# A change to a kernel

A Trainium2 kernel in Tile for eight cores. Each change is traced through the code before it is run; then its result is given, and at the end why.

## The inputs

From the reference program:

~~~python
kernel_name = 'mk_seq_preln_d1_jaxref_r8_cb44a8'
~~~

The reference program's inputs, by name, type and shape, before any split over the cores:

~~~text
L0_attn_x: bfloat16 [4, 1024, 128]
L0_attn_Wq: bfloat16 [128, 128]
L0_attn_bq: bfloat16 [128]
L0_attn_Wk: bfloat16 [128, 128]
L0_attn_bk: bfloat16 [128]
L0_attn_Wv: bfloat16 [128, 128]
L0_attn_bv: bfloat16 [128]
L0_attn_Wo: bfloat16 [128, 128]
L0_attn_bo: bfloat16 [128]
L0_attn_m: bfloat16 [16]
L0_ffn_router_w: bfloat16 [16, 128]
L0_ffn_gate_up_proj: bfloat16 [16, 128, 256]
L0_ffn_down_proj: bfloat16 [16, 128, 128]
L0_ffn_shared_gate_w: bfloat16 [512, 128]
L0_ffn_shared_up_w: bfloat16 [512, 128]
L0_ffn_shared_down_w: bfloat16 [128, 512]
~~~

## The kernel

This version passes the check below.

~~~python
import math
import ml_dtypes
import numpy as np
import concourse.bass as bass
from concourse import mybir
from concourse.libnrt import PhysicalAddress, logical_to_physical_core_id
from concourse.replica_groups import get_dma_mask_from_physical
F32 = mybir.dt.float32
BF16 = mybir.dt.bfloat16
FP16 = mybir.dt.float16
I16 = mybir.dt.int16
I32 = mybir.dt.int32
AF = mybir.ActivationFunctionType
ALU = mybir.AluOpType
AX = mybir.AxisListType
POOL = mybir.EngineType.Pool
CAP = 72
NE = 16
SCL = float(2 ** 36)
HLN = 18.0 * math.log(2.0)
def input_shard_spec():
    return {"L0_attn_x": (("core_a", "core_b"), "hbm", None)}
def _consts():
    i = np.arange(128)
    blk = (i[:, None] // 8 == i[None, :] // 8).astype(np.float64)
    upper = 1.0 * (i[:, None] < i[None, :]) - 8192.0 * np.eye(128)
    ones = np.ones((128, 128))
    iota_e = np.tile(512.0 * np.arange(16.0), (128, 4))
    first = np.concatenate([np.eye(128), np.eye(128) - 1.0 / 128.0], axis=1)
    rest = np.concatenate([blk, upper, ones, iota_e, ones / 128.0], axis=1)
    return first.astype(ml_dtypes.bfloat16), rest.astype(ml_dtypes.bfloat16)
def _slotcodes():
    p = np.arange(128)[:, None]
    c = np.arange(8)[None, :]
    main = 512 * (2 * c + p // 64) + p % 64
    extra = 512 * (p // 8) + 64 + p % 8
    return (np.concatenate([main, extra], axis=1) - 8192).astype(np.float32)
def kernel(tc, ins, outs):
    nc = tc.nc
    ET = mybir.EngineType
    with (
        tc.sbuf_pool(name="w", bufs=1) as wp,
        tc.sbuf_pool(name="s", bufs=1) as sp,
        tc.sbuf_pool(name="rot", bufs=3) as rp,
        tc.psum_pool(name="ps", bufs=6) as pp,
        tc.psum_pool(name="pf", bufs=1) as pf,
        tc.manual_schedule(engines={ET.PE, ET.Activation, ET.DVE, ET.SP, ET.Pool}),
    ):
        _emit(tc, ins, outs, wp, sp, rp, pp, pf)
def _emit(tc, ins, outs, wp, sp, rp, pp, pf):
    nc = tc.nc
    ET = mybir.EngineType
    x = ins["L0_attn_x"]
    out = outs[0]
    g = [list(range(8))]
    kw = dict(start=False, stop=True, skip_group_check=True)
    k0 = dict(start=True, stop=False, skip_group_check=True)
    def J(j, w=128):
        return slice(j * w, j * w + w)
    def row(n):
        return ins[n][:].rearrange("(o f) -> o f", o=1)
    def ps(dt=F32):
        return pp.tile([128, 512 if dt == F32 else 1024], dt, name="ps")
    def v4(t):
        return t[:].rearrange("p (a b) -> p a b", a=4)
    c1, c2 = _consts()
    cstA = wp.tile([128, 256], BF16, name="cstA")
    ident, cen = cstA[:, 0:128], cstA[:, 128:256]
    xt = sp.tile([128, 4, 128], BF16, name="xt")
    cst = wp.tile([128, c2.shape[1]], BF16, name="cst")
    wkqv = wp.tile([128, 3, 128], BF16, name="wkqv")
    bkqv = wp.tile([128, 3, 128], BF16, name="bkqv")
    brow = wp.tile([128, 128], BF16, name="brow")
    mrow = wp.tile([128, 16], BF16, name="mrow")
    wo = wp.tile([128, 128], BF16, name="wo")
    rw = wp.tile([16, 128], BF16, name="rw")
    sg = wp.tile([128, 4, 128], BF16, name="sg")
    su = wp.tile([128, 4, 128], BF16, name="su")
    sd = wp.tile([128, 512], BF16, name="sd")
    wgu = [wp.tile([128, 8, 256], BF16, name=f"wgu{h}") for h in range(2)]
    wd = wp.tile([128, NE, 128], BF16, name="wd")
    scode = wp.tile([128, 9], F32, name="scode")
    nc.sync.dma_start(out=xt[:], in_=x[0].rearrange("(p j) f -> p j f", j=4))
    nc.scalar.dma_start(out=cstA[:], in_=nc.inline_tensor(c1, name="ctab")[:])
    nc.sync.dma_start(out=wkqv[:, 0, :], in_=ins["L0_attn_Wk"][:, :])
    nc.sync.dma_start(out=wkqv[:, 1, :], in_=ins["L0_attn_Wq"][:, :])
    nc.scalar.dma_start(out=bkqv[:, 0, :], in_=row("L0_attn_bk").broadcast_to([128, 128]))
    nc.sync.dma_start(out=wkqv[:, 2, :], in_=ins["L0_attn_Wv"][:, :])
    nc.scalar.preload_act_table_set("natural_log_exp_and_others")
    nc.sync.dma_start(out=bkqv[:, 2, :], in_=row("L0_attn_bv").broadcast_to([128, 128]))
    nc.sync.dma_start(out=bkqv[:, 1, :], in_=row("L0_attn_bq").broadcast_to([128, 128]))
    nc.gpsimd.dma_start(out=mrow[:], in_=row("L0_attn_m").broadcast_to([128, 16]))
    nc.gpsimd.dma_start(out=wo[:], in_=ins["L0_attn_Wo"][:, :])
    nc.gpsimd.dma_start(out=rw[:], in_=ins["L0_ffn_router_w"][:, :])
    nc.gpsimd.dma_start(out=brow[:], in_=row("L0_attn_bo").broadcast_to([128, 128]))
    nc.gpsimd.dma_start(out=scode[:], in_=nc.inline_tensor(_slotcodes(), name="stab")[:])
    nc.sync.dma_start(out=cst[:], in_=nc.inline_tensor(c2, name="ctab2")[:])
    nc.sync.dma_start(out=sd[:], in_=ins["L0_ffn_shared_down_w"][:, :])
    nc.sync.dma_start(out=sg[:], in_=ins["L0_ffn_shared_gate_w"][:, :].rearrange("(p c) h -> p c h", c=4))
    nc.sync.dma_start(out=su[:], in_=ins["L0_ffn_shared_up_w"][:, :].rearrange("(p c) h -> p c h", c=4))
    blk, upper, ones = (cst[:, J(i)] for i in range(3))
    irow, avg = cst[:, 384:448], cst[:, 448:576]
    pid = nc.sync.partition_id()
    dmy = wp.tile([128, 128], BF16, name="dmy")
    nc.vector.memset(dmy[:], 0.0)
    eps = wp.tile([128, 4], F32, name="eps")
    for i, v in enumerate((1e-5, 1e-19, HLN, 0.0)):
        nc.vector.memset(eps[:, i:i + 1], v)
    recv = sp.tile([128, 2, 8, 256], BF16, name="recv")
    srecv = sp.tile([128, 128], FP16, name="srecv")
    fins = [pf.tile([128, 512], F32, name="fina"), pf.tile([128, 512], F32, name="finb")]
    def fin(j):
        return fins[j % 2][:, J(j // 2)]
    def warm(n, w=4):
        for _ in range(n):
            nc.tensor.matmul(fins[0][:, 0:w * 128].rearrange("p (a b) -> p a b", a=w), lhsT=dmy[:],
                             rhs=dmy[:].unsqueeze(1).broadcast_to([128, w, 128]), start=True, stop=True)
    def hold(b, n, w=3):
        for _ in range(n):
            nc.tensor.matmul(fins[b][:, 0:w * 128].rearrange("p (a b) -> p a b", a=w), lhsT=dmy[:],
                             rhs=dmy[:].unsqueeze(1).broadcast_to([128, w, 128]), **kw)
    warm(6)
    p_xT = ps(BF16)
    for j in range(4):
        nc.tensor.transpose(p_xT[:, J(j)], xt[:, j, :], ident)
    xT = sp.tile([128, 512], BF16, name="xT")
    p_cw = ps()
    cw = wp.tile([128, 384], FP16, name="cw")
    nc.tensor.matmul(p_cw[:, 0:128], lhsT=cen, rhs=wkqv[:, 0, :], **k0)
    p_cw2 = ps()
    nc.tensor.matmul(p_cw2[:, 0:128], lhsT=cen, rhs=wkqv[:, 1, :], **k0)
    st6 = sp.tile([128, 4, 6], F32, name="st6")
    mv = sp.tile([128, 4, 2], F32, name="mv")
    for j in range(4):
        nc.vector.bn_stats(out=st6[:, j, :], in_=xt[:, j, :])
    for j in range(4):
        nc.vector.bn_aggr(out=mv[:, j, :], in_=st6[:, j, :])
    lnv = sp.tile([128, 4], F32, name="lnv")
    std = sp.tile([128, 4], F32, name="std")
    rs1 = sp.tile([128, 4], F32, name="rs1")
    nc.vector.tensor_copy(out=xT[:], in_=p_xT[:, 0:512])
    nc.scalar.activation(lnv[:], mv[:, :, 1], AF.Ln, bias=eps[:, 0:1])
    nc.scalar.copy(cw[:, 0:128], p_cw[:, 0:128])
    nc.scalar.activation(std[:], lnv[:], AF.Exp, scale=0.5, bias=eps[:, 3:4])
    em = sp.tile([128, 16], F32, name="em")
    nc.gpsimd.tensor_scalar(out=em[:], in0=mrow[:], scalar1=-1.0, scalar2=80.0, op0=ALU.mult, op1=ALU.min)
    nc.scalar.activation(em[:], em[:], AF.Exp, bias=eps[:, 3:4])
    nc.gpsimd.tensor_scalar(out=em[:], in0=em[:], scalar1=1.0, scalar2=None, op0=ALU.add)
    nc.scalar.activation(rs1[:], lnv[:], AF.Exp, scale=-0.5, bias=eps[:, 3:4])
    dgs = sp.tile([128, 4, 128], FP16, name="dgs")
    for j in range(4):
        nc.vector.tensor_scalar(out=dgs[:, j, :], in0=ident, scalar1=std[:, j:j + 1], scalar2=None, op0=ALU.mult)
    nc.vector.reciprocal(out=em[:], in_=em[:])
    p_v, p_k, p_q = ps(), ps(), ps()
    ss = sp.tile([128, 4, 16], F32, name="ss")
    sq = sp.tile([128, 4, 16, 8], F32, name="sq")
    rk = sp.tile([128, 4, 16], F32, name="rk")
    kn = sp.tile([128, 4, 128], FP16, name="kn")
    vv = sp.tile([128, 4, 128], FP16, name="vv")
    woT = wp.tile([128, 144], BF16, name="woT")
    rhl = wp.tile([128, 2, 16], BF16, name="rhl")
    boc = wp.tile([128, 1], BF16, name="boc")
    wox = wp.tile([128, 144], FP16, name="wox")
    box = wp.tile([128, 144], FP16, name="box")
    def proj_w(p, i):
        for j in range(4):
            nc.tensor.matmul(p[:, J(j)], lhsT=xT[:, J(j)], rhs=cw[:, J(i)], start=(j == 0), stop=False, skip_group_check=True)
    def proj_b(p, i):
        for j in range(4):
            nc.tensor.matmul(p[:, J(j)], lhsT=dgs[:, j, :], rhs=bkqv[:, i, :], **kw)
    warm(1, 2)
    proj_w(p_k, 0)
    nc.tensor.matmul(p_cw2[:, 128:256], lhsT=cen, rhs=wkqv[:, 2, :], **kw)
    nc.scalar.copy(cw[:, 128:384], p_cw2[:, 0:256])
    rs12 = sp.tile([128, 4], F32, name="rs12")
    nc.gpsimd.tensor_scalar(out=rs12[:], in0=rs1[:], scalar1=1e12, scalar2=None, op0=ALU.mult)
    dgr = sp.tile([128, 4, 128], FP16, name="dgr")
    for j in range(4):
        nc.gpsimd.tensor_scalar(out=dgr[:, j, :], in0=ident, scalar1=rs1[:, j:j + 1], scalar2=64.0, op0=ALU.mult, op1=ALU.mult)
    proj_b(p_k, 0)
    for h in range(2):
        nc.scalar.activation(sq[:, J(h, 2)].rearrange("p a b c -> p (a b c)"), p_k[:, J(h, 256)], AF.Square)
    dgf = dgs[:].rearrange("p a b -> p (a b)")
    nc.tensor.matmul(p_q[:], lhsT=cw[:, J(1)], rhs=xT[:], **k0)
    nc.tensor.matmul(p_q[:], lhsT=bkqv[:, 1, :], rhs=dgf, **kw)
    sqq = sp.tile([128, 512], BF16, name="sqq")
    nc.scalar.activation(sqq[:], p_q[:], AF.Square)
    proj_w(p_v, 2)
    proj_b(p_v, 2)
    p_t = ps(BF16)
    nc.tensor.transpose(p_t[:, 0:128], wo[:], ident)
    nc.tensor.transpose(p_t[:, 128:144], rw[:], ident[0:16, 0:16])
    for h in range(2):
        nc.vector.tensor_reduce(out=ss[:, J(h, 2)], in_=sq[:, J(h, 2)], axis=AX.X, op=ALU.add)
    nc.scalar.activation(rk[:], ss[:], AF.Ln, scale=SCL, bias=eps[:, 1:2])
    nc.vector.tensor_copy(out=woT[:], in_=p_t[:, 0:144])
    nc.scalar.activation(rk[:], rk[:], AF.Exp, scale=-0.5, bias=eps[:, 2:3])
    nc.scalar.activation(em[:], em[:], AF.Exp, scale=-math.log(1024.0), bias=eps[:, 3:4])
    em8 = sp.tile([128, 16, 8], FP16, name="em8")
    nc.gpsimd.tensor_copy(out=em8[:], in_=em[:].unsqueeze(2).broadcast_to([128, 16, 8]))
    p_ss = fins[1]
    nc.tensor.matmul(p_ss[:], lhsT=blk, rhs=sqq[:], start=True, stop=True)
    p_r, p_t2 = ps(), ps(BF16)
    for i, src in enumerate((sg, su)):
        for c in range(4):
            nc.tensor.transpose(p_t2[:, (4 * i + c) * 128:(4 * i + c + 1) * 128], src[:, c, :], ident)
    nc.tensor.matmul(p_r[:, 0:16], lhsT=cen, rhs=woT[:, 128:144], **k0)
    nc.tensor.matmul(p_r[:, 16:17], lhsT=brow[:], rhs=avg[:, 0:1], **kw)
    nc.tensor.matmul(p_r[:, 20:21], lhsT=em8[:].rearrange("p a b -> p (a b)"), rhs=avg[:, 0:1], **kw)
    for h in range(2):
        nc.vector.tensor_tensor(out=vv[:, J(h, 2)], in0=p_v[:, J(h, 256)].rearrange("p (a b) -> p a b", a=2),
                                in1=rs1[:, J(h, 2)].unsqueeze(2).broadcast_to([128, 2, 128]), op=ALU.mult)
    nc.vector.tensor_tensor(out=rk[:], in0=rk[:], in1=rs12[:].unsqueeze(2).broadcast_to([128, 4, 16]), op=ALU.min)
    rq = sp.tile([128, 512], F32, name="rq")
    nc.scalar.activation(rq[:], p_ss[:], AF.Ln, scale=SCL, bias=eps[:, 1:2])
    nc.scalar.activation(rq[:], rq[:], AF.Exp, scale=-0.5, bias=eps[:, 2:3])
    for h in range(2):
        nc.vector.tensor_tensor(
            out=kn[:, J(h, 2)].rearrange("p a (b c) -> p a b c", c=8),
            in0=p_k[:, J(h, 256)].rearrange("p (a b c) -> p a b c", a=2, c=8),
            in1=rk[:, J(h, 2)].unsqueeze(3).broadcast_to([128, 2, 16, 8]), op=ALU.mult)
    sdv = sd[:].rearrange("p (f c) -> p c f", c=4)
    for c in range(4):
        nc.tensor.transpose(p_t[:, 512 + c * 128:640 + c * 128], sdv[:, c, :], ident)
    sdT = wp.tile([128, 512], BF16, name="sdT")
    nc.scalar.copy(sdT[:], p_t[:, 512:1024])
    p_s = ps()
    for j in range(4):
        nc.tensor.matmul(p_s[:, 0:128], lhsT=vv[:, j, :], rhs=kn[:, j, :], start=(j == 0), stop=(j == 3), skip_group_check=True)
    p_sb = fins[0]
    nc.tensor.matmul(p_sb[:], lhsT=ones, rhs=dgr[:].rearrange("p a b -> p (a b)"), start=True, stop=True)
    msc = sp.tile([128, 1], F32, name="msc")
    nc.vector.tensor_copy(out=msc[:], in_=p_r[:, 20:21])
    nc.vector.tensor_copy(out=rhl[:, 0], in_=p_r[:, 0:16])
    nc.vector.tensor_copy(out=boc[:], in_=p_r[:, 16:17])
    nc.vector.tensor_tensor(out=rhl[:, 1], in0=p_r[:, 0:16], in1=rhl[:, 0], op=ALU.subtract)
    sT = sp.tile([128, 128], FP16, name="sT")
    nc.vector.scalar_tensor_tensor(out=sT[:], in0=p_s[:, 0:128], scalar=msc[:], in1=blk, op0=ALU.mult, op1=ALU.mult)
    with tc.collective(replica_groups=g, shared_outs=[srecv[:]], sems=1, alternate_barrier_sems=True) as cc:
        for arm in tc.SwitchCoreId([POOL], n=128):
            rank = arm.logical % 8
            src = int(arm) % 128
            dst = logical_to_physical_core_id(arm.logical - rank + (rank ^ 1))
            pa = PhysicalAddress.from_phys(dst, node_id=arm.node_id_4)
            mask = get_dma_mask_from_physical(src_phys=src, dst_phys=dst)
            cc.remote_dma(srecv[:], sT[:], remote_sem=cc.sems[0], pid=pa.pnc, routing_id=pa.rid,
                          dma_engine_mask=mask)
            smask = get_dma_mask_from_physical(src_phys=dst, dst_phys=src)
            cc.wait_inc(cc.sems[0], bin(smask).count("1"), acquire=[srecv[:]])
    iota = wp.tile([128, NE, CAP], I16, name="iota")
    nc.gpsimd.iota(iota[:], pattern=[[512, NE], [1, CAP]], base=-8192, channel_multiplier=0)
    nc.vector.memset(wgu[0][0:1, 0, 0:1], 0.0)
    for h in range(2):
        e0 = slice(8 * h, 8 * h + 8)
        nc.sync.dma_start(out=wgu[h][:], in_=ins["L0_ffn_gate_up_proj"][e0].rearrange("e h f -> h e f"))
    nc.sync.dma_start(out=wd[:], in_=ins["L0_ffn_down_proj"][:].rearrange("e f h -> f e h"))
    nc.vector.scalar_tensor_tensor(out=rq[:], in0=p_sb[:], scalar=1e12 / 64.0, in1=rq[:], op0=ALU.mult, op1=ALU.min)
    qn = sp.tile([128, 512], FP16, name="qn")
    nc.vector.tensor_tensor(out=qn[:], in0=p_q[:], in1=rq[:], op=ALU.mult)
    p_w = ps()
    bocb = boc[:].broadcast_to([128, 128])
    nc.tensor.matmul(p_w[:, 0:128], lhsT=woT[:, 0:128], rhs=cen, **k0)
    for i in range(2):
        nc.tensor.matmul(p_w[:, 128:144], lhsT=woT[:, 0:128], rhs=rhl[:, i], **kw)
    nc.tensor.matmul(p_w[:, 144:272], lhsT=bocb, rhs=cen, **kw)
    for i in range(2):
        nc.tensor.matmul(p_w[:, 272:288], lhsT=bocb, rhs=rhl[:, i], **kw)
    nc.scalar.copy(wox[:], p_w[:, 0:144])
    nc.scalar.copy(box[:], p_w[:, 144:288])
    sgT = wp.tile([128, 512], BF16, name="sgT")
    suT = wp.tile([128, 512], BF16, name="suT")
    p_c, p_l, p_xc, p_cb, p_M = ps(), ps(), ps(), ps(), ps()
    l4 = p_l[:, 0:64].rearrange("p (a b) -> p a b", a=4)
    def x1c(j):
        return p_xc[:, J(j)] if j < 3 else fins[1][:, J(j)]
    nc.tensor.matmul(fins[1][:, 0:256].rearrange("p (a b) -> p a b", a=2), lhsT=avg,
                     rhs=brow[:].unsqueeze(1).broadcast_to([128, 2, 128]), **k0)
    for j in range(4):
        nc.tensor.matmul(x1c(j), lhsT=xT[:, J(j)], rhs=cen, start=(j == 0), stop=False, skip_group_check=True)
    for j in (1, 3):
        nc.tensor.matmul(fin(j), lhsT=xT[:, J(j)], rhs=ident, **kw)
    nc.tensor.matmul(fins[0][:, 0:256].rearrange("p (a b) -> p a b", a=2), lhsT=avg,
                     rhs=brow[:].unsqueeze(1).broadcast_to([128, 2, 128]), **k0)
    for j in (0, 2):
        nc.tensor.matmul(fin(j), lhsT=xT[:, J(j)], rhs=ident, **kw)
    for i, lt in enumerate((sT, srecv)):
        nc.tensor.matmul(p_M[:, 0:144], lhsT=lt[:], rhs=wox[:], start=(i == 0), stop=(i == 1), skip_group_check=True)
        nc.tensor.matmul(p_M[:, 144:272], lhsT=lt[:], rhs=wo[:], **kw)
    mm = sp.tile([128, 272], FP16, name="mm")
    nc.scalar.copy(sgT[:], p_t2[:, 0:512])
    nc.scalar.copy(mm[:, 0:144], p_M[:, 0:144])
    nc.scalar.copy(mm[:, 144:272], p_M[:, 144:272])
    nc.scalar.copy(suT[:], p_t2[:, 512:1024])
    for j in range(4):
        for i in range(2):
            nc.tensor.matmul(l4[:, j], lhsT=xT[:, J(j)], rhs=rhl[:, i], start=(i + j == 0), stop=False, skip_group_check=True)
    nc.tensor.matmul(l4, lhsT=avg, rhs=box[:, 128:144].unsqueeze(1).broadcast_to([128, 4, 16]), **kw)
    for t, n in ((p_xc[:, 0:384], 3), (fins[1][:, 384:512], 1)):
        nc.tensor.matmul(t.rearrange("p (a b) -> p a b", a=n), lhsT=avg,
                         rhs=box[:, 0:128].unsqueeze(1).broadcast_to([128, n, 128]), **kw)
    for j in range(4):
        nc.tensor.matmul(l4[:, j], lhsT=qn[:, J(j)], rhs=mm[:, 128:144], **kw)
    def residual(j):
        nc.tensor.matmul(fin(j), lhsT=qn[:, J(j)], rhs=mm[:, 144:272], **kw)
    for j in range(4):
        if j == 3:
            residual(1)
            residual(3)
        nc.tensor.matmul(x1c(j), lhsT=qn[:, J(j)], rhs=mm[:, 0:128], **kw)
    nc.tensor.matmul(p_c[:, 0:64], lhsT=avg, rhs=irow, **k0)
    def b16(t):
        return t[:].unsqueeze(2).broadcast_to([128, 4, 16])
    mx = sp.tile([128, 4], F32, name="mx")
    nc.vector.tensor_reduce(out=mx[:], in_=l4, axis=AX.X, op=ALU.max)
    ohr = sp.tile([128, 4, 16], BF16, name="ohr")
    nc.vector.tensor_tensor(out=ohr[:], in0=l4, in1=b16(mx), op=ALU.is_ge)
    nc.tensor.matmul(p_c[:, 0:64], lhsT=upper, rhs=ohr[:].rearrange("p a b -> p (a b)"), **kw)
    for j in range(3):
        nb = 3 - j
        nc.tensor.matmul(p_c[:, 16 * (j + 1):64].rearrange("p (a b) -> p a b", a=nb), lhsT=ones,
                         rhs=ohr[:, j:j + 1, :].broadcast_to([128, nb, 16]), **kw)
    for j in range(4):
        nc.tensor.matmul(p_l[:, 64:80], lhsT=ones, rhs=ohr[:, j, :], **kw)
    residual(0)
    residual(2)
    hold(0, 4)
    var2 = sp.tile([128, 4, 2], F32, name="var2")
    st2 = sp.tile([128, 6], F32, name="st2")
    for j in range(3):
        sq2 = sp.tile([128, 128], BF16, name=f"sq2{j}")
        nc.scalar.activation(sq2[:], x1c(j), AF.Square, scale=128.0 ** -0.5, accum_out=var2[:, j, 1:2])
    nc.vector.bn_stats(out=st2[:], in_=x1c(3))
    nc.vector.bn_aggr(out=var2[:, 3, :], in_=st2[:])
    rs2 = sp.tile([128, 4], F32, name="rs2")
    nc.scalar.activation(rs2[:], var2[:, :, 1], AF.Ln, bias=eps[:, 0:1])
    nc.scalar.activation(rs2[:], rs2[:], AF.Exp, scale=-0.5, bias=eps[:, 3:4])
    xc = sp.tile([128, 4, 128], BF16, name="xc")
    code = sp.tile([128, 4], F32, name="code")
    nc.vector.tensor_reduce(out=code[:], in_=p_c[:, 0:64].rearrange("p (a b) -> p a b", a=4), axis=AX.X, op=ALU.min)
    most = sp.tile([1, 1], I32, name="most")
    nc.vector.tensor_reduce(out=most[:], in_=p_l[0:1, 64:80], axis=AX.X, op=ALU.max)
    pt = sp.tile([128, 4, NE * CAP], BF16, name="pt")
    iof = iota[:].rearrange("p a b -> p (a b)")
    xcs = sp.tile([128, 4, 128], BF16, name="xcs")
    z = sp.tile([128, 4], F32, name="z")
    codeh = sp.tile([128, 2, 4], FP16, name="codeh")
    def build_p(j):
        nc.vector.tensor_scalar(out=pt[:, j, :], in0=iof, scalar1=code[:, j:j + 1], scalar2=None, op0=ALU.is_equal)
    def build_x(j):
        nc.vector.tensor_scalar(out=xcs[:, j, :], in0=xc[:, j, :], scalar1=z[:, j:j + 1], scalar2=None, op0=ALU.mult)
    build_p(0)
    nc.vector.tensor_copy(out=codeh[:, 0], in_=code[:])
    nc.vector.scalar_tensor_tensor(out=z[:], in0=mx[:], scalar=-1.0, in1=rs2[:], op0=ALU.mult, op1=ALU.mult)
    nc.scalar.activation(z[:], z[:], AF.Exp, bias=eps[:, 3:4])
    for j in range(4):
        nc.scalar.activation(xc[:, j, :], x1c(j), AF.Copy, scale=rs2[:, j:j + 1])
    nc.vector.tensor_tensor(out=codeh[:, 1], in0=code[:], in1=codeh[:, 0], op=ALU.subtract)
    nc.vector.tensor_scalar(out=z[:], in0=z[:], scalar1=3e38, scalar2=1.0, op0=ALU.min, op1=ALU.add)
    nc.vector.reciprocal(out=z[:], in_=z[:])
    build_x(0)
    for j in range(1, 4):
        build_p(j)
        build_x(j)
    for j in range(4):
        for i in range(2):
            nc.tensor.matmul(p_cb[:, J(j)], lhsT=codeh[:, i, j:j + 1].broadcast_to([128, 128]), rhs=ident,
                             start=(i + j == 0), stop=(i + j == 4), skip_group_check=True)
    cb = sp.tile([128, 512], I16, name="cb")
    x2T = sp.tile([128, 512], BF16, name="x2T")
    groups = [(0, 6), (6, 12), (12, 16)]
    shg = {}
    def shared_mm(c):
        pg, pu = ps(), ps()
        nc.tensor.matmul(pg[:], lhsT=sgT[:, J(c)], rhs=x2T[:], start=True, stop=True)
        nc.tensor.matmul(pu[:], lhsT=suT[:, J(c)], rhs=x2T[:], start=True, stop=True)
        shg[c] = (pg, pu)
    def shared_silu(c):
        pg, pu = shg[c]
        sl = rp.tile([128, 512], BF16, name="sl")
        nc.scalar.activation(sl[:], pg[:], AF.Silu)
        shg[c] = (sl, pu)
    def shared_mul(c):
        sl, pu = shg[c]
        av = rp.tile([128, 512], BF16, name="av")
        nc.vector.tensor_tensor(out=av[:], in0=sl[:], in1=pu[:], op=ALU.mult)
        shg[c] = av
    def shared_down(c, js=range(4)):
        for j in js:
            nc.tensor.matmul(fin(j), lhsT=shg[c][:, J(j)], rhs=sdT[:, J(c)], **kw)
    pds = {}
    def dispatch(gi, js):
        a, b = groups[gi]
        n = (b - a) * CAP
        if gi not in pds:
            pds[gi] = ps()
        for j in js:
            nc.tensor.matmul(pds[gi][:, 0:n], lhsT=xcs[:, j, :], rhs=pt[:, j, a * CAP:b * CAP], start=(j == 0), stop=(j == 3))
    xds = {}
    def xdcopy(gi, eng):
        a, b = groups[gi]
        n = (b - a) * CAP
        xd = rp.tile([128, 432], BF16, name="xd")
        if eng == 0:
            nc.scalar.copy(xd[:, 0:n], pds[gi][:, 0:n])
        else:
            nc.vector.tensor_copy(out=xd[:, 0:n], in_=pds[gi][:, 0:n])
        xds[gi] = xd
    rg = {}
    def routed_mm(gi):
        a, b = groups[gi]
        pg, pu = ps(), ps()
        for e in range(a, b):
            s = slice((e - a) * CAP, (e - a + 1) * CAP)
            nc.tensor.matmul(pg[:, s], lhsT=wgu[e // 8][:, e % 8, 0:128], rhs=xds[gi][:, s], start=True, stop=True)
            nc.tensor.matmul(pu[:, s], lhsT=wgu[e // 8][:, e % 8, 128:256], rhs=xds[gi][:, s], start=True, stop=True)
        rg[gi] = (pg, pu)
    ar = sp.tile([128, NE, CAP], BF16, name="ar")
    def routed_silu(gi):
        a, b = groups[gi]
        n = (b - a) * CAP
        pg, pu = rg[gi]
        sl = rp.tile([128, 512], BF16, name="rsl")
        nc.scalar.activation(sl[:, 0:n], pg[:, 0:n], AF.Silu)
        rg[gi] = (sl, pu)
    def routed_mul(gi):
        a, b = groups[gi]
        ne = b - a
        n = ne * CAP
        sl, pu = rg[gi]
        sl3 = sl[:, 0:n].rearrange("p (e s) -> p e s", s=CAP)
        pu3 = pu[:, 0:n].rearrange("p (e s) -> p e s", s=CAP)
        nc.vector.tensor_tensor(out=ar[:, a:b, :], in0=sl3, in1=pu3, op=ALU.mult)
    ys = {}
    def routed_down(gi):
        a, b = groups[gi]
        py = ps()
        for i in range(b - a):
            e = a + i
            nc.tensor.matmul(py[64 * (e % 2):64 * (e % 2) + 64, J(i // 2)], lhsT=ar[:, e, 0:64], rhs=wd[:, e, :],
                             start=True, stop=True)
        ys[gi] = py
    def ycopy(gi):
        a, b = groups[gi]
        yy = rp.tile([128, 384], BF16, name="yy")
        n = (b - a) * 64
        nc.scalar.copy(yy[:, 0:n], ys[gi][:, 0:n])
        ys[gi] = yy
    def extra_down():
        p_y = ps()
        for e in range(NE):
            nc.tensor.matmul(p_y[:, 8 * e:8 * e + 8], lhsT=wd[:, e, :], rhs=ar[:, e, 64:72], start=(e == 0),
                             stop=(e == NE - 1), skip_group_check=True)
        yx = sp.tile([128, 128], BF16, name="yx")
        nc.scalar.copy(yx[:], p_y[:, 0:128])
        return yx
    def extra_turn(yx):
        p_y = ps(BF16)
        nc.tensor.transpose(p_y[:, 0:128], yx[:], ident)
        ye = sp.tile([128, 128], BF16, name="ye")
        nc.scalar.copy(ye[:], p_y[:, 0:128])
        return ye
    pc = sp.tile([128, 9, 512], BF16, name="pc")
    def combine_mat(c):
        eng = nc.gpsimd if c >= 5 else nc.vector
        eng.tensor_scalar(out=pc[:, c, :], in0=cb[:], scalar1=scode[:, c:c + 1], scalar2=None, op0=ALU.is_equal)
    def combine(gi, js=range(4)):
        a, b = groups[gi]
        for i in range((b - a) // 2):
            for j in js:
                nc.tensor.matmul(fin(j), lhsT=pc[:, a // 2 + i, J(j)], rhs=ys[gi][:, J(i)], **kw)
    nc.scalar.preload_act_table_set("silu_and_others")
    p_x2 = ps()
    worst = nc.values_load(most[:], engines=[ET.PE, ET.Activation, ET.Pool], min_val=0, max_val=512,
                           skip_runtime_bounds_check_because="a count of 512 tokens")
    with tc.If(worst > CAP, preferred_fallthrough_block=False):
        for j in range(4):
            nc.tensor.matmul(p_x2[:, J(j)], lhsT=xcs[:, j, :], rhs=ident, start=True, stop=True)
        xsT = sp.tile([128, 512], BF16, name="xsT")
        nc.scalar.copy(xsT[:], p_x2[:])
        cbx = sp.tile([128, 512], F32, name="cbx")
        nc.scalar.copy(cbx[:], p_cb[:])
        m1 = sp.tile([128, 512], F32, name="m1")
        m2 = sp.tile([128, 512], F32, name="m2")
        m3 = sp.tile([128, 512], BF16, name="m3")
        slx = sp.tile([128, 512], BF16, name="slx")
        upx = sp.tile([128, 512], BF16, name="upx")
        for e in range(NE):
            lo = 512.0 * e - 8192.0
            for h in range(2):
                t = J(h, 256)
                for i in range(2):
                    nc.tensor.matmul(p_x2[:, J(i, 256)], lhsT=wgu[e // 8][:, e % 8, J(i)], rhs=xsT[:, t], start=True, stop=True)
                nc.scalar.activation(slx[:, t], p_x2[:, 0:256], AF.Silu)
                nc.scalar.copy(upx[:, t], p_x2[:, 256:512])
            nc.gpsimd.tensor_scalar(out=m1[:], in0=cbx[:], scalar1=lo + CAP, scalar2=None, op0=ALU.is_ge)
            nc.gpsimd.tensor_scalar(out=m2[:], in0=cbx[:], scalar1=lo + 512.0, scalar2=None, op0=ALU.is_lt)
            nc.gpsimd.tensor_tensor(out=m1[:], in0=m1[:], in1=m2[:], op=ALU.mult)
            nc.gpsimd.tensor_tensor(out=m2[:], in0=slx[:], in1=upx[:], op=ALU.mult)
            nc.gpsimd.tensor_tensor(out=m3[:], in0=m1[:], in1=m2[:], op=ALU.mult)
            for j in range(4):
                nc.tensor.matmul(fin(j), lhsT=m3[:, J(j)], rhs=wd[:, e, :], **kw)
    for gi in range(3):
        dispatch(gi, [0])
    for j in range(4):
        nc.tensor.matmul(p_x2[:, J(j)], lhsT=xc[:, j, :], rhs=ident, start=True, stop=True)
    nc.scalar.copy(x2T[:], p_x2[:, 0:512])
    nc.scalar.copy(cb[:], p_cb[:])
    for c in range(5, 9):
        combine_mat(c)
    for gi in range(3):
        dispatch(gi, [1])
    for gi in range(3):
        dispatch(gi, [2])
    shared_mm(0)
    shared_silu(0)
    combine_mat(0)
    combine_mat(1)
    for gi in range(3):
        dispatch(gi, [3])
    xdcopy(0, 0)
    xdcopy(1, 1)
    xdcopy(2, 0)
    shared_mm(1)
    shared_mul(0)
    shared_silu(1)
    routed_mm(0)
    routed_silu(0)
    shared_mul(1)
    routed_mm(1)
    routed_silu(1)
    shared_down(0)
    routed_mul(0)
    routed_mm(2)
    routed_silu(2)
    routed_mul(1)
    routed_mul(2)
    shared_mm(2)
    shared_silu(2)
    for gi in range(3):
        routed_down(gi)
    ycopy(0)
    combine_mat(2)
    shared_mul(2)
    shared_mm(3)
    ycopy(1)
    shared_silu(3)
    combine_mat(3)
    combine_mat(4)
    yx = extra_down()
    ycopy(2)
    shared_mul(3)
    combine(0, [0, 1, 2])
    ye = extra_turn(yx)
    ob = sp.tile([128, 4, 128], BF16, name="ob")
    def finish(j, eng):
        nc.tensor.matmul(fin(j), lhsT=pc[:, 8, J(j)], rhs=ye[:], **kw)
        shared_down(3, [j])
        if eng == 0:
            nc.vector.tensor_copy(out=ob[:, j, :], in_=fin(j))
        else:
            nc.scalar.copy(ob[:, j, :], fin(j))
    def prep(j):
        shared_down(1, [j])
        combine(1, [j])
        shared_down(2, [j])
        combine(2, [j])
    prep(0)
    finish(0, 0)
    prep(1)
    finish(1, 1)
    for j in range(2, 4):
        if j == 3:
            combine(0, [j])
        prep(j)
        finish(j, j % 2)
    with tc.collective(replica_groups=g, shared_outs=[recv[:]], sems=4, alternate_barrier_sems=True) as cc:
        for arm in tc.SwitchCoreId([POOL], n=128):
            rank = arm.logical % 8
            base = arm.logical - rank
            me = int(arm) % 128
            p0 = logical_to_physical_core_id(base)
            if rank == 0:
                cc.wait_entry_barrier(synchronizes=[recv[:]])
                tot = 0
                for r in range(1, 8):
                    s = logical_to_physical_core_id(base + r)
                    tot += bin(get_dma_mask_from_physical(src_phys=s, dst_phys=p0)).count("1")
                for j in range(4):
                    cc.wait_inc(cc.sems[j], tot, acquire=[recv[:, j // 2]])
            else:
                pa = PhysicalAddress.from_phys(p0, node_id=arm.node_id_4)
                for j in range(4):
                    cc.remote_dma(recv[:, j // 2, rank, J(j % 2)], ob[:, j], remote_sem=cc.sems[j], pid=pa.pnc, routing_id=pa.rid,
                                  dma_engine_mask=get_dma_mask_from_physical(src_phys=me, dst_phys=p0))
    of = out[:, :, :].rearrange("b (h p c j) f -> p c (b h) (j f)", h=2, c=2, j=2)
    with tc.If(pid < 1):
        for c in range(2):
            nc.sync.dma_start(out=of[:, c, 0], in_=ob[:, 2 * c:2 * c + 2].rearrange("p a b -> p (a b)"))
            nc.sync.dma_start(out=of[:, c, 1:8], in_=recv[:, c, 1:8])
~~~

## The check

Each version is built for the chip and then run in the instruction-level simulator with its race detector on. The run must end, and the outputs must be finite and agree with the reference within bounds. A version can fail by a data race, a semaphore race, a deadlock, NaN or inf, wrong values, a read of memory that it has not written, or a refusal by the build. The simulator fills memory that was never written with NaN and refuses most reads of bytes that still belong to an earlier tile. Tile gives a tile its slot at its first write; tiles of one tag take their slots in the order in which the code first writes them, while other ready work may be reordered; a deadlock over slots is found when the kernel is built.

## Change 1, to the kernel above

~~~diff
--- before.py
+++ after.py
@@ -279,10 +279,6 @@
         nc.tensor.matmul(x1c(j), lhsT=xT[:, J(j)], rhs=cen, start=(j == 0), stop=False, skip_group_check=True)
     for j in (1, 3):
         nc.tensor.matmul(fin(j), lhsT=xT[:, J(j)], rhs=ident, **kw)
-    nc.tensor.matmul(fins[0][:, 0:256].rearrange("p (a b) -> p a b", a=2), lhsT=avg,
-                     rhs=brow[:].unsqueeze(1).broadcast_to([128, 2, 128]), **k0)
-    for j in (0, 2):
-        nc.tensor.matmul(fin(j), lhsT=xT[:, J(j)], rhs=ident, **kw)
     for i, lt in enumerate((sT, srecv)):
         nc.tensor.matmul(p_M[:, 0:144], lhsT=lt[:], rhs=wox[:], start=(i == 0), stop=(i == 1), skip_group_check=True)
         nc.tensor.matmul(p_M[:, 144:272], lhsT=lt[:], rhs=wo[:], **kw)
@@ -308,6 +304,10 @@
             residual(3)
         nc.tensor.matmul(x1c(j), lhsT=qn[:, J(j)], rhs=mm[:, 0:128], **kw)
     nc.tensor.matmul(p_c[:, 0:64], lhsT=avg, rhs=irow, **k0)
+    nc.tensor.matmul(fins[0][:, 0:256].rearrange("p (a b) -> p a b", a=2), lhsT=avg,
+                     rhs=brow[:].unsqueeze(1).broadcast_to([128, 2, 128]), **k0)
+    for j in (0, 2):
+        nc.tensor.matmul(fin(j), lhsT=xT[:, J(j)], rhs=ident, **kw)
     def b16(t):
         return t[:].unsqueeze(2).broadcast_to([128, 4, 16])
     mx = sp.tile([128, 4], F32, name="mx")
@@ -479,24 +479,21 @@
         nc.scalar.copy(xsT[:], p_x2[:])
         cbx = sp.tile([128, 512], F32, name="cbx")
         nc.scalar.copy(cbx[:], p_cb[:])
-        m1 = sp.tile([128, 512], F32, name="m1")
-        m2 = sp.tile([128, 512], F32, name="m2")
-        m3 = sp.tile([128, 512], BF16, name="m3")
-        slx = sp.tile([128, 512], BF16, name="slx")
-        upx = sp.tile([128, 512], BF16, name="upx")
         for e in range(NE):
             lo = 512.0 * e - 8192.0
+            xm = rp.tile([128, 512], BF16, name="xm")
+            m3 = rp.tile([128, 512], BF16, name="m3")
+            slx = rp.tile([128, 512], BF16, name="slx")
+            upx = rp.tile([128, 512], BF16, name="upx")
+            nc.gpsimd.scalar_tensor_tensor(out=xm[:], in0=cbx[:], scalar=lo + CAP, in1=xsT[:], op0=ALU.is_ge, op1=ALU.mult)
+            nc.gpsimd.scalar_tensor_tensor(out=xm[:], in0=cbx[:], scalar=lo + 512.0, in1=xm[:], op0=ALU.is_lt, op1=ALU.mult)
             for h in range(2):
                 t = J(h, 256)
                 for i in range(2):
-                    nc.tensor.matmul(p_x2[:, J(i, 256)], lhsT=wgu[e // 8][:, e % 8, J(i)], rhs=xsT[:, t], start=True, stop=True)
+                    nc.tensor.matmul(p_x2[:, J(i, 256)], lhsT=wgu[e // 8][:, e % 8, J(i)], rhs=xm[:, t], start=True, stop=True)
                 nc.scalar.activation(slx[:, t], p_x2[:, 0:256], AF.Silu)
                 nc.scalar.copy(upx[:, t], p_x2[:, 256:512])
-            nc.gpsimd.tensor_scalar(out=m1[:], in0=cbx[:], scalar1=lo + CAP, scalar2=None, op0=ALU.is_ge)
-            nc.gpsimd.tensor_scalar(out=m2[:], in0=cbx[:], scalar1=lo + 512.0, scalar2=None, op0=ALU.is_lt)
-            nc.gpsimd.tensor_tensor(out=m1[:], in0=m1[:], in1=m2[:], op=ALU.mult)
-            nc.gpsimd.tensor_tensor(out=m2[:], in0=slx[:], in1=upx[:], op=ALU.mult)
-            nc.gpsimd.tensor_tensor(out=m3[:], in0=m1[:], in1=m2[:], op=ALU.mult)
+            nc.gpsimd.tensor_tensor(out=m3[:], in0=slx[:], in1=upx[:], op=ALU.mult)
             for j in range(4):
                 nc.tensor.matmul(fin(j), lhsT=m3[:, J(j)], rhs=wd[:, e, :], **kw)
     for gi in range(3):
~~~

### Trace

1. Inventory, in diff order.
 - Hunk 1 takes out of the early PE stream the `fins[0][:, 0:256]` bias matmul (`**k0`) and the two `fin(j)` identity matmuls for j in (0, 2).
 - Hunk 2 puts the same three matmuls back after `nc.tensor.matmul(p_c[:, 0:64], lhsT=avg, rhs=irow, **k0)`. The bank is that of `fina`, columns 0:256.
 - Hunk 3, inside `tc.If(worst > CAP)`, drops `m1`, `m2` and the single `m3`, `slx`, `upx` of pool `sp`. Each of the 16 trips now takes `xm`, `m3`, `slx`, `upx` from `rp` (bufs=3). Masking moves from the activations to the input, by two `nc.gpsimd.scalar_tensor_tensor` calls, and the matmul's `rhs` changes from `xsT` to `xm`.

2. Moved start flag: does a `start=True` matmul now clear live sums? `fin(j)` is `fins[j % 2][:, J(j // 2)]`, so j=0 is `fins[0]` 0:128 and j=2 is `fins[0]` 128:256. Between the old and the new place PE writes `p_M`, `l4`, `p_xc`, `fins[1]` 384:512, `residual(1)`, `residual(3)` and `p_c`. The two residuals land in `fins[1]` 0:128 and 128:256. Nothing in that stretch writes `fins[0]`. The first accumulations into it after the moved matmuls, `residual(0)` and `residual(2)`, stand after the `p_l` counts, hence after the new place. The Trainium skill's PSUM page states that `first_mm` clears bits over the whole 2 KiB bank and that matmuls complete in program order. Bits are therefore cleared once, the bias overwrites 0:256, then identity, residual and later terms add.

3. Columns 256:384 of `fins[0]`: `hold(0, 4)` has w=3 and writes 0:384 without start. In 0:256 it adds zeros from `dmy`; in 256:384 the bits are clear after the k0, so the first trip overwrites with zero and later trips add zero. No later `fin` reads those columns. Here the moved code still precedes `hold`.

4. The earlier owner of the bank: `p_sb = fins[0]` is written by the `ones` x `dgr` matmul and read by DVE in `nc.vector.scalar_tensor_tensor(out=rq[:], in0=p_sb[:], ...)`. Does the move lose the wait between that read and the k0 write? Both go through the same tile `fina`, and the write stands after the read in the code at the old place and at the new one, so Tile records the write-after-read at either. In addition, `qn` is made from `rq`, and the `l4` matmuls with `lhsT=qn[:, J(j)]` now run on PE before the k0. The read is long finished, so no bank conflict on `fins[0]` arises.

5. Could the new position make a waiting cycle? The three matmuls need `brow`, `avg`, `xT`, `ident`, all produced early and independent of `mx` or `ohr`. No pool slot is taken. The cycle question is empty here.

6. Neighbours on PE: before them is the `p_c` k0, after them `p_c` with `ohr`. Different bank, and `p_c`'s open group is untouched because `fins[0]` has its own bank (pp 6 + pf 2 = 8 banks).

7. New operands of the branch. `xm` is BF16 [128, 512], `cbx` F32 [128, 512], `xsT` BF16 [128, 512], all SBUF, so the rule that GpSimd cannot touch PSUM is kept: `cbx` and `xsT` are ACT copies of `p_cb` and `p_x2`. The operands share start partition 0 and shape. The form `scalar_tensor_tensor` appears in the passing code only on the Vector engine; the Trainium skill does not say whether Pool takes it. No printed line refuses it, but it remains an open risk of the build.

8. Arithmetic for e=0: lo = -8192, bounds -8120 and -7680. First op: `(cbx >= -8120) * xsT`; second: `(cbx < -7680) * xm`, in place. A token outside gives zero columns, so gate and up are 0, Silu(0)*0 = 0 and `m3` is 0. A token inside gives the same product as before, since multiplying by 1.0 changes nothing in BF16. e=8 uses lo = -4096 with `wgu[1]` index 0; e=15 has lo = -512, bounds -440 and 0. The old `m1*m2` product gated the same set. Does the token axis match? `p_cb` is code broadcast over partitions, tokens on the free axis, and `xsT` has tokens there as well; it does.

9. In-place second op: `out=xm`, `in1=xm`, same addresses, same dtype, elementwise. Core k works on partitions 16k..16k+15 in both instructions, so the cross-core staleness hazard between consecutive Pool instructions does not occur; Tile also tracks the tile.

10. Slots. Each of the four new tags has 3 slots.
 - e=0..2: fresh slots.
 - e=3: `xm` waits for the PE matmuls of e=0 that read `xm`; `slx` and `upx` (ACT) wait for Pool's multiply of e=0; `m3` (Pool) waits for PE's `fin` matmuls of e=0.
 - e=15 reuses slots of e=12.
 Per trip the order is Pool `xm`, PE, ACT, Pool `m3`, PE. Every wait points to an earlier trip, and each queue issues earlier trips first. Nothing waits backwards.

11. Reads before writes: `slx` halves 0:256 and 256:512 are both written over h=0,1, `upx` alike, before the multiply reads all 512. `xm` is fully written before `rhs=xm[:, t]`. The producers `cbx` and `xsT` stand before the loop.

12. `p_x2` reuse: h=1 matmuls overwrite columns that ACT read at h=0, and e=0 overwrites what `xsT` copied. All on tile `p_x2`, ordered by the tracked accesses. Engines used are PE, Activation and Pool, which match `values_load(... engines=[ET.PE, ET.Activation, ET.Pool])`; DVE is not drawn in.

13. Space: new 4 tags x 3 x 1024 = 12288 bytes against 2 x 2048 + 3 x 1024 = 7168 removed, growth 5120. The large tiles (`pt` 9216, `pc` 9216, `recv` 8192, `wgu` 8192, `wd` 4096 and the rest) come to roughly 100 KiB, well below about 208 KiB.

14. Weighing. The riskiest new access is the moved k0 on `fins[0]`; it closes because `residual(0)` comes after it and the `p_sb` reader feeds `qn`, consumed earlier on PE. The rewritten branch gives the same masked product. The remaining doubt is Pool's acceptance of `scalar_tensor_tensor`. The forecast is that the version will pass.

Verdict before the run: it passes the check (chance of passing: 80 in 100).

### Result

The version was refused by the build.

~~~text
ValueError: I-717: Engine Pool is invalid for TensorScalarPtr instruction. Must be DVE. A scalar_tensor_tensor runs only on the Vector engine (DVE), and the compiler refuses the program. Use nc.vector.scalar_tensor_tensor
~~~

## Trying a fix

Step 7 named this as an open risk. I-717 refuses both `nc.gpsimd.scalar_tensor_tensor` calls that write `xm`: Pool is invalid, only DVE may run them. A repair can use other Pool instructions for the mask; moving to `nc.vector` would bring in DVE, which `engines=` of `values_load` leaves out.

~~~diff
--- before.py
+++ after.py
@@ -486,6 +486,9 @@
             slx = rp.tile([128, 512], BF16, name="slx")
             upx = rp.tile([128, 512], BF16, name="upx")
-            nc.gpsimd.scalar_tensor_tensor(out=xm[:], in0=cbx[:], scalar=lo + CAP, in1=xsT[:], op0=ALU.is_ge, op1=ALU.mult)
-            nc.gpsimd.scalar_tensor_tensor(out=xm[:], in0=cbx[:], scalar=lo + 512.0, in1=xm[:], op0=ALU.is_lt, op1=ALU.mult)
+            xk = rp.tile([128, 512], BF16, name="xk")
+            nc.gpsimd.tensor_scalar(out=xm[:], in0=cbx[:], scalar1=lo + CAP, scalar2=None, op0=ALU.is_ge)
+            nc.gpsimd.tensor_scalar(out=xk[:], in0=cbx[:], scalar1=lo + 512.0, scalar2=None, op0=ALU.is_lt)
+            nc.gpsimd.tensor_tensor(out=xm[:], in0=xm[:], in1=xk[:], op=ALU.mult)
+            nc.gpsimd.tensor_tensor(out=xm[:], in0=xm[:], in1=xsT[:], op=ALU.mult)
             for h in range(2):
                 t = J(h, 256)
~~~

The passing kernel already ran `tensor_scalar` and `tensor_tensor` on Pool in this branch, so I-717 should go. The masks are 0 or 1, exact in BF16, so `xm` keeps its meaning. `xk` adds 3 x 1024 = 3072 bytes per partition, and its users are Pool alone, so its slots close no cycle. What remains is a fault that the refusal hid, in the rotating tiles inside the `If` or in the moved `fins[0]` start; neither looks likely. Chance of passing: 88 in 100.

The patched version passed the check.

The run confirms that the build accepts the four Pool calls and that the check passes; the patched version was not run on a chip. It does not show whether `worst > CAP` held, so the masked branch may not have been exercised. The patch cures the fault and keeps input masking, the rotating tiles and the moved `fins[0]` matmuls. It gives up the fused form: four Pool instructions in place of two.

## Why change 1 failed

The deciding rule comes from the build's message: `scalar_tensor_tensor` runs only on the Vector engine. No ordering or arithmetic is involved: an illegal pairing of operation and engine is enough.

The passing kernel uses the operation three times, for `sT`, `rq` and `z`, each as `nc.vector.scalar_tensor_tensor`. Its Pool mask was protected by using only `tensor_scalar` and `tensor_tensor`.

On a chip. The build refuses this version, so no program exists and nothing reaches a chip.

The trace in hindsight. Step 7 met the deciding place and left it open. Step 14 kept it as the remaining doubt, ranked the moved k0 as the riskiest new access and forecast a pass, which the verdict put at 80 in 100.

The printed code pointed the other way. Every compute call on `nc.gpsimd` in the passing kernel is a `tensor_scalar`, `tensor_tensor`, `tensor_copy` or `iota`. The removed lines of the branch built the mask from separate `tensor_scalar` and `tensor_tensor` calls on Pool. That is suggestive rather than proof; the rule itself comes from the message.

The counts of the failing version hold on recount: growth 12288 - 7168 = 5120 bytes, and bounds -8120 and -7680 for e=0. Steps 2 to 4 on the moved `fins[0]` matmuls also stand, and the patched version keeps that move. Its `xk` adds 3072 bytes, so the growth over the passing kernel becomes 8192 bytes per partition.

To carry over. When a change fuses elementwise steps into `scalar_tensor_tensor` on `nc.gpsimd`, check that the engine accepts that operation as well as its operands: the build's message allows it on the Vector engine only.
